# A change to a kernel

A Trainium2 kernel in raw Bass. Each change is traced through the code before it is run; then its result is given, and at the end why.

## The inputs

From the reference program:

~~~python
kernel_name = 'mk_gnn_ffn_d1_gnn_r16_d39c63'
~~~

The reference program's inputs, by name, type and shape:

~~~text
x: float32 [6250, 256]
src: int32 [100000]
dst: int32 [100000]
L0_gnn_W: float32 [256, 256]
L0_gnn_att_src: float32 [8, 32]
L0_gnn_att_dst: float32 [8, 32]
L0_gnn_bias: float32 [256]
L0_gnn_W_res: float32 [256, 256]
L0_gnn_ln1_g: float32 [256]
L0_gnn_ln1_b: float32 [256]
L0_gnn_ln2_g: float32 [256]
L0_gnn_ln2_b: float32 [256]
L0_gnn_ffn_w1: float32 [256, 1024]
L0_gnn_ffn_b1: float32 [1024]
L0_gnn_ffn_w2: float32 [1024, 256]
L0_gnn_ffn_b2: float32 [256]
L0_ffn_Wr: float32 [256, 8]
L0_ffn_br: float32 [8]
L0_ffn_ln_g: float32 [8, 256]
L0_ffn_ln_b: float32 [8, 256]
L0_ffn_W1: float32 [8, 256, 1024]
L0_ffn_b1: float32 [8, 1024]
L0_ffn_W2: float32 [8, 1024, 256]
L0_ffn_b2: float32 [8, 256]
~~~

## The kernel

This version passes the check below. Parts that the changes do not touch are left out, as marked.

~~~python
from contextlib import ExitStack
import concourse.bass as bass
from concourse import mybir
F32 = mybir.dt.float32
I32 = mybir.dt.int32
BF16 = mybir.dt.bfloat16
U32 = mybir.dt.uint32
F32R = mybir.dt.float32r
ALU = mybir.AluOpType
ACT = mybir.ActivationFunctionType
AX = mybir.AxisListType
P = 128
BIG = 1.0e30
EPS = 1e-5
SLOPE = 0.2
def build(nc, x, src, dst, gW, att_src, att_dst, g_bias, gW_res, ln1_g, ln1_b, ln2_g, ln2_b,
          f_w1, f_b1, f_w2, f_b2, Wr, br, ln_g, ln_b, W1, b1, W2, b2, out):
    N, D = x.shape
    HEADS, HD = att_src.shape
    HID = f_w1.shape[1]
    E = Wr.shape[1]
    KC = D // P
    MC = HID // P
    NT = -(-N // P)
    NB = -(-NT // 4)
    EB = 256
    NEB = dst.shape[0] // EB
    WIN = NT + 1
    GS = 8
    NG = -(-(NEB + NT - 1) // GS)
    NSTEP = NG * GS
    NK = -(-NSTEP // P)
    GT = 2 * GS
    HC = HD + 1
    AGG = HEADS * HC
    ROW = AGG + HEADS
    WROW = ROW + HEADS
# ... lines 38 to 40 left out
    CAP = -(-N // SLOT) * SLOT + SLOT
# ... lines 42 to 46 left out
    with ctx:
        pe, dve, act, pool, sp = nc.tensor, nc.vector, nc.scalar, nc.gpsimd, nc.sync
        def sem(name):
            return ctx.enter_context(nc.semaphore(name))
# ... lines 51 to 71 left out
        PIECE = 512
        NPIECE = 2 * WSZ // PIECE
        split_w = dram("split_w", [E + 1, 2, 2, P, WSZ])
        bank = [ctx.enter_context(nc.psum_tensor(f"bank{i}", [P, 512], F32)) for i in range(8)]
        def keep(name, shape, dt=F32):
            return ctx.enter_context(nc.sbuf_tensor(name, shape, dt))
# ... lines 78 to 81 left out
        ones = keep("ones", [P, P])
# ... lines 83 to 94 left out
        win_mem = keep("win_mem", [P, WIN * WROW])
        win = cut(win_mem, 0, WIN, WROW)
        early = ExitStack()
        def sb1(name, shape, dt=F32):
            return early.enter_context(nc.sbuf_tensor(name, shape, dt))
        OH0 = NGB * GT * ROW
        OT0 = OH0 + 2 * GT * P
        edge_mem = sb1("edge_mem", [P, OT0 + 2 * GT * P])
        def part(offset, *shape):
            return cut(edge_mem, offset, *shape)
        def half_part(offset):
            return part(offset, GT * P // 2).bitcast(BF16).rearrange("p (t n) -> p t n", n=P)
        gath = [part(i * GT * ROW, GT, ROW) for i in range(NGB)]
        onehot = [part(OH0 + i * GT * P, GT, P) for i in range(2)]
        onehot16 = [half_part(OT0 + i * GT * P // 2) for i in range(2)]
        onehot_t = [half_part(OT0 + (2 + i) * GT * P // 2) for i in range(2)]
        o = 2 * GT * ROW
        xs = [part(o + i * 4 * D, 4, D) for i in range(3)]
        o += 12 * D
        xnT = [part(o + i * KC * 512, KC, 512) for i in range(2)]
        o += 2 * KC * 512
        Wc = part(o, KC, D + 2 * HEADS)
        o += KC * (D + 2 * HEADS)
        att = part(o, 2, D)
        att_tmp = part(o + 2 * D, D)
        assert o + 3 * D <= OH0 and KC * P == D
        src_col = sb1("src_col", [P, NK * P, 2], I32)
        dst_col = sb1("dst_col", [P, NK * P, 2])
        last_col = sb1("last_col", [P, NK * P, 2])
# ... lines 124 to 129 stand in the diff
        Wres = sb1("Wres", [P, KC, D])
        bias_row = sb1("bias_row", [1, D])
        xn_in, res_out = [[sb1(f"{n}{i}", [P, D]) for i in range(2)] for n in ("xn_in", "res_out")]
        PB0 = OH0
        first = part(PB0, NEB).bitcast(I32)
        first_w = part(PB0 + 400, NEB)
        iota_b = part(PB0 + 800, 400).bitcast(I32)
        le = part(PB0 + 1200, NEB)
        rows_i = part(PB0 + 1600, NK, EB).bitcast(I32)
        rows_s = part(PB0 + 1600 + NK * EB, NK, EB)
        rows_d = part(PB0 + 1600 + 2 * NK * EB, NK, EB + 2)
# ... lines 141 to 146 stand in the diff
        kcol = sb1("kcol", [P, NK], I32)
        iota_col = sb1("iota_col", [P, 1])
        tk_i = sb1("tk_i", [P, NK], I32)
        iota_i = part(OT0 + 2 * GT * P - P, P).bitcast(I32)
        seg_new = [sb1(f"seg_new{i}", [HEADS * GS, EB]) for i in range(2)]
        seg_last = [sb1(f"seg_last{i}", [HEADS * GS, EB]) for i in range(2)]
        seg_max = sb1("seg_max", [HEADS * GS, EB])
        asrc = sb1("asrc", [P, 2, GS, HEADS])
        cand = sb1("cand", [P, 2, GS, 3, HEADS + 1], BF16)
# ... lines 156 to 161 stand in the diff
        max_sum = sb1("max_sum", [P, GS, HEADS + 1])
        rest = sb1("rest", [P, GS, 2 * HEADS])
        shift0 = sb1("shift0", [P, GS, HEADS])
        absent = sb1("absent", [P, GS])
        exponent = sb1("exponent", [P, GT + GS, HEADS])
        score, scale_arg = exponent[:, 0:GT, :], exponent[:, GT:GT + GS, :]
        piece_full = [sb1(f"piece_full{i}", [P, PIECE]) for i in range(2)]
        piece_hi, piece_lo = ([sb1(f"piece_{n}{i}", [P, PIECE], F32R) for i in range(2)] for n in ("hi", "lo"))
# ... lines 170 to 185 left out
        def sb2(name, shape, dt=F32):
            return middle.enter_context(nc.sbuf_tensor(name, shape, dt))
        BUF = GT * ROW
# ... lines 189 to 227 left out
        def sb3(name, shape, dt=F32):
            return late.enter_context(nc.sbuf_tensor(name, shape, dt))
# ... lines 230 to 253 left out
        pool_const, dve_const, dve_step, act_step, pool_step = (
            sem(n) for n in ("pool_const", "dve_const", "dve_step", "act_step", "pool_step"))
# ... lines 256 to 259 left out
        x_turned, xnT_ready = sem("x_turned"), sem("xnT_ready")
        h_made, h_kept, table_written = sem("h_made"), sem("h_kept"), sem("table_written")
        turned_stored = [sem(f"turned_stored{i}") for i in range(2)]
        res_consts, res_made, res_kept = sem("res_consts"), sem("res_made"), sem("res_kept")
        xn_loaded, residual_written = [[sem(f"{n}{i}") for i in range(2)] for n in ("xn_loaded", "residual_written")]
# ... lines 265 to 270 stand in the diff
        seg_loaded = [sem(f"seg_loaded{i}") for i in range(2)]
        oh_ready, oht_ready, oh_wide = sem("oh_ready"), sem("oht_ready"), sem("oh_wide")
        oht_step = sem("oht_step")
        places_loaded = [sem(f"places_loaded{i}") for i in range(2)]
        asrc_ready, asrc_turned = sem("asrc_ready"), sem("asrc_turned")
# ... lines 276 to 279 left out
        scale_taken, parts_ready = sem("scale_taken"), sem("parts_ready")
# ... lines 281 to 286 left out
        def nodes_sp():
# ... lines 288 to 290 left out
            for s, vec in enumerate((att_src, att_dst)):
                sp.dma_start(att[:, s, :], vec.rearrange("h d -> (h d)").unsqueeze(0).to_broadcast([P, D])).then_inc(const_loaded, 16)
# ... lines 293 to 312 left out
        def store_table(b):
            n = tiles_of(b)
            sp.wait_ge(h_kept, 4 * b + n)
            sp.wait_ge(win_set, 2)
            sp.dma_start(node_table[rows_of(b), :].rearrange("(t p) c -> p t c", p=P),
                         win[:, 4 * b:4 * b + n, 0:ROW]).then_inc(table_written, 16)
# ... lines 319 to 321 left out
        def load_x(b):
# ... lines 323 to 329 left out
            if n > 1:
                sp.dma_start(buf[:, 0:n - 1, :], x[4 * b * P:(NT - 1) * P, :].rearrange("(t p) d -> p t d", p=P)).then_inc(x_loaded[b % 3], 16)
            sp.dma_start(buf[0:last_rows, n - 1, :], x[(NT - 1) * P:N, :]).then_inc(x_loaded[b % 3], 16)
# ... lines 333 to 335 left out
        def step(ins):
            ins.then_inc(dve_step, 1)
            dve_steps[0] += 1
            return dve_steps[0]
# ... lines 340 to 355 left out
        def nodes_dve():
# ... lines 357 to 361 left out
            dve.memset(win[:, :, 0:AGG].rearrange("p w (h c) -> p w h c", c=HC)[:, :, :, HD:HC], 1.0).then_inc(win_set, 1)
            dve.wait_ge(win_set, 1)
            dve.memset(win[:, NT, :], 0.0).then_inc(win_set, 1)
# ... lines 365 to 393 left out
        def node_stats(b):
# ... lines 395 to 403 left out
            dve.tensor_scalar(mv[:, 0:n, 1], mv[:, 0:n, 1], 1.0 + EPS, EPS * EPS, ALU.mult, ALU.add).then_inc(stats_ready, 1)
# ... lines 405 to 411 left out
        def nodes_pool():
            pool.memset(ident[:, :], 0.0).then_inc(pool_const, 1)
            pool.memset(ones[:, :], 1.0).then_inc(pool_const, 1)
# ... lines 415 to 419 left out
            pool.iota(fill_id[:, :], pattern=[[1, 2]], base=NT * P, channel_multiplier=2).then_inc(pool_const, 1)
# ... lines 421 to 431 left out
        def nodes_pe():
            pe.wait_ge(pool_const, 7)
            for i in range(NB + 2):
# ... lines 435 to 444 left out
                if i >= 2:
# ... lines 446 to 448 left out
                    for j in range(tiles_of(b)):
                        w = 4 * b + j
                        if w >= 3:
                            pe.wait_ge(h_kept, w - 2)
# ... lines 453 to 456 left out
        def nodes_act():
            for i in range(NB + 2):
# ... lines 459 to 469 left out
                if i >= 2:
                    b = i - 2
                    act.wait_ge(win_set, 2)
                    for j in range(tiles_of(b)):
# ... lines 474 to 477 left out
                        act.copy(win[:, w, AGG:WROW], bank[2 + w % 3][:, D:D + 2 * HEADS]).then_inc(h_kept, 1)
        dst_rows = dst.rearrange("(b e) -> b e", e=EB)
        src_rows = src.rearrange("(b e) -> b e", e=EB)
        COLS = (7, 8, 10)
# ... lines 482 to 496 left out
        def prep_pool(i):
# ... lines 498 to 500 left out
            if i in GATHER_AT:
                pool.wait_ge(steps_located, 1)
                half = -(-NK // 2)
                for c in (range(half), range(half, NK))[GATHER_AT.index(i)]:
                    at = bass.IndirectOffsetOnAxis(ap=tk_i[:, c:c + 1], axis=0)
                    pool.indirect_dma_start(rows_i[:, c, :], None, dst_rows, at).then_inc(rows_gathered, 16)
                    pool.indirect_dma_start(rows_s[:, c, :].bitcast(I32), None, src_rows, at).then_inc(rows_gathered, 16)
        def prep_pe(i):
            if i == 0:
                pe.wait_ge(firsts_ready, 1)
                pe.wait_ge(pool_const, 7)
                pe.matmul(bank[7][:, 0:NEB], ones[0:1, :], first_w[0:1, :], start=True, stop=True).then_inc(firsts_spread, 1)
            if i == 4:
                pe.wait_ge(steps_located, 2)
# ... lines 515 to 520 stand in the diff
                else:
                    pe.wait_ge(src_as_float, 1)
                at = COLS.index(i)
                for j in range(2):
                    if at >= 1:
                        pe.wait_ge(cols_copied, 2 * (at - 1) + j + 1)
                    for c in range(NK):
                        source = (src_f[:, c, j * P:(j + 1) * P], rows_d[:, c, 1 + j * P:1 + (j + 1) * P],
                                  rows_n[:, c, j * P:(j + 1) * P])[at]
                        ins = pe.transpose(bank[5 + j][:, c * P:(c + 1) * P], source, ident[:, :])
                    ins.then_inc(cols_turned, 1)
        def prep_dve(i):
            if i == 0:
# ... lines 534 to 537 left out
                t = step(dve.tensor_scalar(first_w[0:1, :], first[0:1, :], float(NT - 1), None, ALU.min))
# ... lines 539 to 541 left out
                dve.tensor_tensor(first_w[0:1, :], first_w[0:1, :], iota_b[0:1, 0:NEB], ALU.add).then_inc(firsts_ready, 1)
            if i in COUNT_AT:
# ... lines 544 to 549 left out
                for c in (range(half), range(half, NK))[COUNT_AT.index(i)]:
                    t = step(dve.tensor_scalar(le, bank[7][:, 0:NEB], kf[:, c:c + 1], None, ALU.is_le))
                    dve.wait_ge(dve_step, t)
                    t = step(dve.tensor_reduce(tf[:, c:c + 1], le, AX.X, ALU.add))
                    dve.wait_ge(dve_step, t)
            if i == COUNT_AT[1]:
                t = step(dve.tensor_scalar(tf, tf, -1.0, None, ALU.add))
                dve.wait_ge(dve_step, t)
                dve.tensor_copy(tk_i[:, :], tf).then_inc(steps_located, 1)
                t = step(dve.tensor_tensor(wf, kf, tf, ALU.subtract))
                dve.wait_ge(dve_step, t)
                dve.tensor_scalar(kf, wf, float(P), None, ALU.mult).then_inc(steps_located, 1)
                dve.wait_ge(steps_located, 2)
# ... lines 563 to 570 stand in the diff
                for k in range(1, GS):
                    t = step(dve.tensor_single_scalar(win_delta[:, :, k], win_delta[:, :, k], 3 + 3 * k, ALU.logical_shift_left))
# ... lines 573 to 578 stand in the diff
                dve.wait_ge(dve_step, t)
                for c in range(NK):
                    t = step(dve.tensor_scalar(rows_d[:, c, 1:EB + 1], rows_i[:, c, :], kf[:, c:c + 1], None, ALU.subtract))
                dve.wait_ge(dve_step, t)
                dve.tensor_copy(src_f, rows_s.bitcast(I32)).then_inc(src_as_float, 1)
                dve.tensor_copy(rows_p, rows_d[:, :, 1:EB + 1]).then_inc(places_made, 1)
                for c in range(NK):
                    t = step(dve.tensor_tensor(rows_n[:, c, :], rows_d[:, c, 1:EB + 1], rows_d[:, c, 0:EB], ALU.not_equal))
                dve.wait_ge(dve_step, t)
                dve.tensor_scalar(rows_n, rows_n, -BIG, None, ALU.mult).then_inc(new_ready, 1)
            if i in COLS:
                target = (src_col, dst_col, last_col)[COLS.index(i)]
                for j in range(2):
                    dve.wait_ge(cols_turned, 2 * COLS.index(i) + j + 1)
                    dve.tensor_copy(target[:, :, j], bank[5 + j][:, 0:NK * P]).then_inc(cols_copied, 1)
            if i == 9:
                dve.wait_ge(steps_stored, 16)
                for c in range(NK):
                    ins = dve.tensor_tensor(rows_n[:, c, :], rows_d[:, c, 1:EB + 1], rows_d[:, c, 2:EB + 2], ALU.not_equal)
                ins.then_inc(last_ready, 1)
        b_asrc, b_cand = bank[0], bank[0]
        EW, MW = 3 * 2 * HEADS, 3 * (HEADS + 1)
        E_CUT = 512 // EW
        edge_banks = ((bank[1], 0, 0, E_CUT), (bank[7], 0, E_CUT, GT))
        MS0 = (GT - E_CUT) * EW
        assert MS0 + GS * MW <= 512
# ... lines 605 to 628 left out
        def load_piece(i):
            e, which, q = piece_at(i)
            columns = (HID, D)[which]
            whole, part = (1, columns // PIECE) if columns >= PIECE else (PIECE // columns, 1)
            at, width = q // part * whole, min(columns, PIECE)
            if i >= 2:
                sp.wait_ge(piece_low, i - 1)
            sp.dma_start(piece_full[i % 2][:, :].rearrange("p (k c) -> p k c", k=whole),
                         W_pieces[which][e][:, at:at + whole, q % part * width:(q % part + 1) * width]).then_inc(piece_loaded[i % 2], 16)
# ... lines 638 to 647 left out
        def high_piece(i):
# ... lines 649 to 652 left out
            act.copy(piece_hi[i % 2][:, :], piece_full[i % 2][:, :]).then_inc(piece_high, 1)
# ... lines 654 to 677 left out
        def edges_sp():
            sp.dma_start(br_b[:, :], br.unsqueeze(0).to_broadcast([P, E])).then_inc(small_loaded, 16)
# ... lines 680 to 691 left out
            sp.dma_start(bias_row[:, :], g_bias.unsqueeze(0)).then_inc(res_consts, 16)
# ... lines 693 to 699 left out
            for g in range(NG):
# ... lines 701 to 707 left out
                sp.dma_start(seg_new[g % 2][:, :], step_new[r, :].unsqueeze(1).to_broadcast([GS, HEADS, EB])).then_inc(seg_loaded[g % 2], 16)
                sp.dma_start(seg_last[g % 2][:, :], step_last[r, :].unsqueeze(1).to_broadcast([GS, HEADS, EB])).then_inc(seg_loaded[g % 2], 16)
                if g >= 2:
                    sp.wait_ge(edge_vals, g - 1)
                sp.dma_start(onehot_t[g % 2].rearrange("p t n -> p (t n)"),
                             step_place[r, :].rearrange("k e -> (k e)").unsqueeze(0).to_broadcast([P, GS * EB])).then_inc(places_loaded[g % 2], 16)
                next_residual(g - 2)
            next_residual(NG - 2)
            next_residual(NG - 1)
# ... lines 717 to 723 left out
        def next_residual(w):
            if 0 <= w < NT:
                store_residual(w)
                if w + 2 < NT:
                    load_xn(w + 2)
        def residual_product(w):
# ... lines 730 to 736 left out
            pe.matmul(b_res, ones[0:1, :], bias_row[0:1, :], start=False, stop=True).then_inc(res_made, 1)
        def keep_residual(w):
            act.wait_ge(res_made, w + 1)
            if w >= 2:
# ... lines 741 to 746 stand in the diff
            act.wait_ge(place_rows_stored, 16)
            for g in range(-1, NG + 1):
                n = g + 1
                if n < NG:
# ... lines 751 to 754 left out
                    act.copy(asrc[:, :, :, :], gb[:, :, :, AGG:ROW].rearrange("p k j h -> p j k h")).then_inc(asrc_ready, 1)
# ... lines 756 to 764 left out
                    act.activation(o16, o16, ACT.Relu, scale=-1.0, bias=ones[:, 0:1]).then_inc(oh_ready, 1)
                    oht = onehot_t[n % 2].rearrange("p t n -> p (t n)")
                    act.wait_ge(places_loaded[n % 2], 16 * (n // 2 + 1))
                    act.activation(oht, oht, ACT.Abs, scale=-1.0, bias=iota_col[:, 0:1]).then_inc(oht_step, 1)
                    for i in pieces_of(n):
                        high_piece(i)
                    act.wait_ge(oht_step, n + 1)
                    act.activation(oht, oht, ACT.Relu, scale=-1.0, bias=ones[:, 0:1]).then_inc(oht_ready, 1)
                if 0 <= g - 1 < NT:
                    keep_residual(g - 1)
                if n < NG:
                    values = b_cand[:, EB:EB + P].rearrange("p (j k h) -> p j k h", j=2, k=GS)
                    if n >= 1:
                        act.wait_ge(maxima_made, n)
                    act.copy(cand[:, :, :, 0, HEADS:HEADS + 1],
                             last_col[:, n * GS:(n + 1) * GS, :].rearrange("p k j -> p j k").unsqueeze(3))
                    act.wait_ge(cand_turned, n + 1)
                    act.copy(cand[:, :, :, 0, 0:HEADS], values).then_inc(cand_high, 1)
                if 0 <= g < NG:
                    act.wait_ge(scale_taken, g + 1)
# ... lines 785 to 789 left out
                if n < NG:
                    act.wait_ge(cand_left, n + 1)
                    act.copy(cand[:, :, :, 1, 0:HEADS], cand_rest[:, :, :, :]).then_inc(cand_middle, 1)
                if 0 <= g < NG:
                    act.wait_ge(oh_ready, g + 1)
# ... lines 795 to 800 stand in the diff
            pe.wait_ge(h_kept, NT)
            pe.wait_ge(xnT_ready, KC * NB)
            pe.wait_ge(dve_const, 3)
            for g in range(-1, NG + 1):
                n = g + 1
                if g >= 1:
                    for k in range(GS):
                        sum_step(g - 1, k)
                        if k == 1 and g - 1 < NT:
                            residual_product(g - 1)
                if n < NG:
# ... lines 812 to 817 left out
                if 0 <= g < NG:
# ... lines 819 to 844 left out
        def sum_step(g, k):
            at = g * GS + k
            pe.wait_ge(weighted, NM * g + piece_of(2 * k + 1) + 1)
            pe.wait_ge(oh_wide, g + 1)
            if at >= 3:
                pe.wait_ge(added, at - 2)
            for j in range(2):
                ins = pe.matmul(bank[4 + at % 3][:, 0:AGG], onehot[g % 2][:, 2 * k + j, :], gath[g % NGB][:, 2 * k + j, 0:AGG],
                                start=(j == 0), stop=(j == 1))
            ins.then_inc(summed, 1)
        def edges_dve():
            words = {}
            def window(g, k):
                if g not in words:
                    words[g] = dve.value_load(win_word[0:1, g:g + 1], min_val=0, max_val=(1 << 27) - 1)
                w = words[g] & 63
                if k:
                    w = w + ((words[g] >> (3 + 3 * k)) & 7)
                return nc.s_assert_within(w, 0, WIN - 1, skip_runtime_bounds_check_because="a step's window is at most WIN - 1")
            def node_chain(g):
                ms = max_sum[:, :, :]
                window(g, 0)
                dve.wait_ge(maxima_made, g + 1)
                dve.tensor_reduce(ms, b_ms.rearrange("p (k i c) -> p k c i", i=3, c=HEADS + 1), AX.X, ALU.add).then_inc(maxima_read, 1)
# ... lines 869 to 894 stand in the diff
                t = step(dve.scalar_tensor_tensor(shift0[:, :, :], old[:, :, 0:HEADS], SLOPE, old[:, :, 0:HEADS], ALU.mult, ALU.max))
                yield
                dve.wait_ge(dve_step, t)
                t = step(dve.tensor_copy(parts[:, :, 0, :], nodeval[:, :, :]))
                if g >= 1:
                    dve.wait_ge(weights_ready, g)
                dve.tensor_tensor(scale_arg, shift0[:, :, :], nodeval[:, :, HEADS:2 * HEADS], ALU.subtract).then_inc(scale_taken, 1)
                yield
                dve.wait_ge(dve_step, t)
                t = step(dve.tensor_tensor(rest[:, :, :], nodeval[:, :, :], parts[:, :, 0, :], ALU.subtract))
                yield
                dve.wait_ge(dve_step, t)
                t = step(dve.tensor_copy(parts[:, :, 1, :], rest[:, :, :]))
                yield
                dve.wait_ge(dve_step, t)
                dve.tensor_tensor(parts[:, :, 2, :], rest[:, :, :], parts[:, :, 1, :], ALU.subtract).then_inc(parts_ready, 1)
            def messages(g, m):
                first_, end = PIECES_M[m]
                r = slice(first_, end)
                rows_ = gath[g % NGB][:, r, 0:AGG].rearrange("p t (h c) -> p t h c", c=HC)
# ... lines 915 to 920 stand in the diff
            for g in range(-1, NG + 1):
                n = g + 1
                if g >= 0:
                    small = node_chain(g) if g < NG else iter(())
                    next(small, None)
                    for k in range(GS if g >= 1 else 0):
                        p, at = g - 1, (g - 1) * GS + k
# ... lines 928 to 930 left out
                        w = window(p, k)
                        acc = win[:, w, 0:AGG]
                        acc_h = acc.rearrange("p (h c) -> p h c", c=HC)
                        dve.wait_ge(weights_ready, p + 1)
                        if at:
                            dve.wait_ge(added, at)
                        t_scaled = step(dve.tensor_tensor(acc_h, acc_h, scale[:, k, :].unsqueeze(2).to_broadcast([P, HEADS, HC]), ALU.mult))
                        next(small, None)
                        dve.wait_ge(dve_step, t_scaled)
                        dve.wait_ge(summed, at + 1)
                        dve.tensor_tensor(acc, acc, bank[4 + at % 3][:, 0:AGG], ALU.add).then_inc(added, 1)
# ... lines 942 to 944 left out
                if n < NG:
# ... lines 946 to 951 left out
                    dve.tensor_tensor_scan(seg_max[:, :], seg_new[n % 2][:, :], b_asrc[0:HEADS * GS, 0:EB], -BIG, ALU.add, ALU.max).then_inc(scanned, 1)
                    dve.wait_ge(scanned, n + 1)
                    dve.tensor_tensor(seg_max[:, :], seg_max[:, :], seg_last[n % 2][:, :], ALU.mult).then_inc(masked, 1)
# ... lines 955 to 1028 left out
        def layer_sp():
            pieces_stored(sp, N_PIECES)
            sp.wait_ge(summed, GS * (NG - 3))
            for i, to in enumerate((fw1_hi, fw1_lo)):
                sp.dma_start(to.rearrange("p a b -> p (a b)").bitcast(F32), split_w[E, 0, i, :, :]).then_inc(w1_loaded, 16)
            sp.wait_ge(summed, GS * (NG - 2))
            for i, to in enumerate((fw2_hi, fw2_lo)):
                sp.dma_start(to.rearrange("p a b -> p (a b)").bitcast(F32), split_w[E, 1, i, :, :]).then_inc(w2_loaded, 16)
            sp.wait_ge(summed, GS * (NG - 1))
            sp.dma_start(g2_row, ln2_g.unsqueeze(0).to_broadcast([P, D])).then_inc(layer_vectors, 16)
# ... lines 1039 to 1041 left out
            sp.wait_ge(added, GS * NG)
            sp.dma_start(cst, f_b2.unsqueeze(0).to_broadcast([P, D])).then_inc(layer_vectors, 16)
            sp.dma_start(ln2_b_row, ln2_b.unsqueeze(0).to_broadcast([P, D])).then_inc(layer_vectors, 16)
            sp.wait_ge(filling_ready, 1)
            sp.dma_start(out[NT * P:, :].rearrange("(p i) c -> p i c", i=2), filling[:, :, 0:D]).then_inc(filled_sp, 16)
# ... lines 1047 to 1056 left out
        def load_residual(b):
# ... lines 1058 to 1060 left out
            if b == 0:
                sp.wait_ge(residual_written[0], 16 * ((NT + 1) // 2))
                sp.wait_ge(residual_written[1], 16 * (NT // 2))
            sp.dma_start(res_in[i][:, 0:n, :], residual[batch_rows(b), :].rearrange("(t p) d -> p t d", p=P)).then_inc(res_loaded[i], 16)
        def load_rows(b):
# ... lines 1066 to 1072 left out
            if n > 1:
                sp.dma_start(x_in[i][:, 0:n - 1, :], x[tiles_before(b) * P:(NT - 1) * P, :].rearrange("(t p) d -> p t d", p=P)).then_inc(rows_loaded[i], 16)
            sp.dma_start(x_in[i][0:last_rows, n - 1, :], x[(NT - 1) * P:N, :]).then_inc(rows_loaded[i], 16)
        def row_loads(b):
            return 16 * (b // 2 + 1) + (16 if b == NB - 1 and batch_tiles(b) > 1 else 0)
        def layer_act():
            act.wait_ge(small_loaded, 16 * n_small)
            act.wait_ge(added, GS * NG)
# ... lines 1081 to 1124 left out
        def copy_zT(b):
# ... lines 1126 to 1128 left out
            for k in range(KC):
                act.wait_ge(z_turned, KC * b + k + 1)
                act.copy(zT[:, k, 0:n * P], z_bank(b, k)[:, 0:n * P]).then_inc(zT_ready, 1)
# ... lines 1132 to 1155 left out
        def layer_pool_program():
            pool.wait_ge(added, GS * NG)
# ... lines 1158 to 1160 left out
            pool.iota(ids[:, :], pattern=[[P, NT]], base=0, channel_multiplier=1).then_inc(layer_pool, 1)
# ... lines 1162 to 1181 left out
        def dispatch(b):
# ... lines 1183 to 1185 left out
            for j in range(batch_tiles(b)):
                w = tiles_before(b) + j
                r = P if w < NT - 1 else last_rows
                for s_ in range(2):
                    pool.indirect_dma_start(
                        expert_rows, bass.IndirectOffsetOnAxis(ap=pos[0:r, b % 2, j, s_:s_ + 1], axis=0),
                        win[0:r, w, 0:XROW], None).then_inc(dispatched[b % 2], 16)
        def layer_pe():
            pe.wait_ge(small_loaded, 16 * n_small)
            pe.wait_ge(added, GS * NG)
# ... lines 1196 to 1214 left out
        def hid_product(b, m):
            n, at = batch_tiles(b), MC * b + m
# ... lines 1217 to 1263 left out
        def logits(b):
# ... lines 1265 to 1267 left out
            for j in range(batch_tiles(b)):
                for k in range(KC):
                    ins = pe.matmul(bank[6][:, j * E:(j + 1) * E], zT[:, k, j * P:(j + 1) * P], wr_sb[:, k, :],
                                    start=(k == 0), stop=(k == KC - 1))
            ins.then_inc(logits_made, 1)
        def count_places(b):
# ... lines 1274 to 1277 left out
            for j in range(n):
                for i in range(j + 1):
                    pe.matmul(bank[6][:, j * E:(j + 1) * E], (tri16 if i == j else ones16)[:, :], both[:, i, :],
                              start=(i == 0), stop=(i == j))
            for i in range(n):
                ins = pe.matmul(bank[6][:, 4 * E:5 * E], ones16[:, :], both[:, i, :], start=(i == 0), stop=(i == n - 1))
            ins.then_inc(counted, 1)
        def layer_dve_program():
            dve.wait_ge(small_loaded, 16 * n_small)
            dve.wait_ge(added, GS * NG)
            pieces_stored(dve, N_PIECES)
            def v(ins):
                dve.wait_ge(dve_step, step(ins))
            def row_stats(b, which, first_, end):
                stats, mv, _ = norm_bufs[which]
                for j in range(first_, end):
                    t = step(dve.bn_stats(stats[:, j, :], rows[b % 4][:, j, :]))
                dve.wait_ge(dve_step, t)
# ... lines 1296 to 1299 left out
            def merge(b):
                n, i, r = batch_tiles(b), b % 2, rows[b % 4]
                wv = win[:, tiles_before(b):tiles_before(b) + n, 0:AGG].rearrange("p t (h c) -> p t h c", c=HC)
                rv = r[:, 0:n, :].rearrange("p t (h d) -> p t h d", d=HD)
                v(dve.reciprocal(rec[:, 0:n, :].unsqueeze(3), wv[:, :, :, HD:HC]))
# ... lines 1305 to 1307 left out
                v(dve.tensor_tensor(rv, wv[:, :, :, 0:HD], rec[:, 0:n, :].unsqueeze(3).to_broadcast([P, n, HEADS, HD]), ALU.mult))
                yield
                dve.wait_ge(res_loaded[i], 16 * (b // 2 + 1))
                dve.tensor_tensor(r[:, 0:n, :], r[:, 0:n, :], res_in[i][:, 0:n, :], ALU.add).then_inc(res_used, 1)
                dve.wait_ge(res_used, b + 1)
                yield
# ... lines 1314 to 1316 left out
                dve.tensor_scalar(var, var, EPS, None, ALU.add).then_inc(m_stats, 1)
                yield
            def merge_scale(b):
# ... lines 1320 to 1322 left out
                dve.scalar_tensor_tensor(m_nm[:, 0:n], mv[:, 0:n, 0], -1.0, rstd[:, 0:n], ALU.mult, ALU.mult).then_inc(m_scaled, 1)
            def z_statistics(b, i):
# ... lines 1325 to 1329 left out
                dve.tensor_scalar(z_arg[:, 0, first_:end], var, EPS, None, ALU.add).then_inc(z_stats, 1)
                dve.tensor_scalar(z_arg[:, 1, first_:end], var, 1.0 + EPS, EPS * EPS, ALU.mult, ALU.add).then_inc(z_stats, 1)
            def z_scale(b, i):
# ... lines 1333 to 1335 left out
                dve.scalar_tensor_tensor(z_nm[:, :, first_:end], mu.unsqueeze(1).to_broadcast([P, 2, end - first_]), -1.0, z_rs[:, :, first_:end],
                                         ALU.mult, ALU.mult).then_inc(z_scaled, 1)
            def base(b):
# ... lines 1339 to 1345 left out
                dve.tensor_tensor(r, r, x_in[i][:, 0:n, :], ALU.add).then_inc(base_ready, 1)
# ... lines 1347 to 1353 left out
            def add_ff(b, j):
# ... lines 1355 to 1359 left out
                dve.tensor_tensor(r, r, bank[4 + j % 2][:, 0:D], ALU.add).then_inc(x1_ready, 1)
            def gates_shift(b):
# ... lines 1362 to 1364 left out
                dve.tensor_tensor(p, bank[6][:, 0:n * E].rearrange("p (t e) -> p t e", e=E),
                                  br_b[:, :].unsqueeze(1).to_broadcast([P, n, E]), ALU.add).then_inc(logits_read, 1)
                dve.wait_ge(logits_read, b + 1)
                v(dve.tensor_reduce(tok[:, 0, 0:n], p, AX.X, ALU.max))
                dve.tensor_tensor(p, p, tok[:, 0, 0:n].unsqueeze(2).to_broadcast([P, n, E]), ALU.subtract).then_inc(probs_shifted, 1)
# ... lines 1370 to 1382 left out
            def gates_rows(b):
# ... lines 1384 to 1392 left out
                dve.tensor_tensor(both[:, 0:n, :], s2[:, :, 0, :], s2[:, :, 1, :], ALU.add).then_inc(both_ready, 1)
# ... lines 1394 to 1398 left out
                dve.tensor_copy(win[:, w0:w0 + n, D:D + 1].bitcast(I32), ids[:, w0:w0 + n].unsqueeze(2)).then_inc(gated, 1)
                dve.wait_ge(gated, b + 1)
            def places(b):
# ... lines 1402 to 1406 left out
                dve.tensor_tensor(filled[:, :], filled[:, :], bank[6][:, 4 * E:5 * E], ALU.add).then_inc(places_read, 1)
# ... lines 1408 to 1414 left out
            def setup():
                dve.wait_ge(layer_pool, 5)
                dve.tensor_copy(tri16[:, :], tri[:, :]).then_inc(layer_dve, 1)
                dve.tensor_copy(ones16[:, :], ones[:, :]).then_inc(layer_dve, 1)
                dve.tensor_scalar(filled[:, :], iota_row[:, 0:E], float(CAP), None, ALU.mult).then_inc(layer_dve, 1)
# ... lines 1420 to 1482 left out
        def layer_ended(eng):
# ... lines 1484 to 1489 left out
            eng.wait_ge(ff_made, NT)
# ... lines 1491 to 1499 left out
        def experts_sp():
            sp.wait_ge(slots_ready, 1)
            for e in range(1, E, 2):
                at = sp.value_load(fill_at[0:1, e:e + 1], min_val=0, max_val=E * CAP)
                sp.dma_start(expert_rows[bass.ds(at, SLOT), :].rearrange("(p i) c -> p i c", i=2), filling[:, :, :]).then_inc(filled_sp, 16)
# ... lines 1505 to 1535 left out
            for j in range(NS + 3):
# ... lines 1537 to 1546 left out
                if j == 0:
                    sp.dma_start(b2_b, b2.rearrange("e d -> (e d)").unsqueeze(0).to_broadcast([P, E * D]).rearrange("p (e d) -> p e d", d=D)).then_inc(b2_loaded, 16)
# ... lines 1549 to 1553 left out
        def experts_dve():
# ... lines 1555 to 1582 left out
            dve.tensor_tensor(slot_i[:, 2, 2:NS], se[:, 2:NS], se[:, 0:NS - 2], ALU.not_equal).then_inc(slots_ready, 1)
# ... lines 1584 to 1586 left out
            def take(j):
# ... lines 1588 to 1598 left out
                dve.tensor_copy(slot_gate[:, j % NTB, :].unsqueeze(2), xmeta[j % 3][:, :, bass.ds(e + 1, 1)]).then_inc(tok_taken, 1)
# ... lines 1600 to 1611 left out
            def result(j):
                if j == 0:
                    dve.wait_ge(b2_loaded, 16)
                for t in range(2):
# ... lines 1616 to 1619 left out
                    dve.tensor_tensor(y, bank[5 + t][:, 0:D], b2_b[:, expert[j], :], ALU.add).then_inc(y_read, 1)
                    dve.wait_ge(y_read, 2 * j + t + 1)
                    dve.tensor_scalar(y, y, slot_gate[:, j % NTB, t:t + 1], None, ALU.mult).then_inc(y_ready, 1)
# ... lines 1623 to 1635 left out
        def experts_act():
            act.wait_ge(slots_ready, 1)
            for e in range(0, E, 2):
                at = act.value_load(fill_at[0:1, e:e + 1], min_val=0, max_val=E * CAP)
                act.dma_start(expert_rows[bass.ds(at, SLOT), :].rearrange("(p i) c -> p i c", i=2), filling[:, :, :]).then_inc(filled_act, 16)
# ... lines 1641 to 1654 left out
            for j in range(NS + 2):
                jt, jf = j - 1, j - 2
                for m in range(MC):
                    if 0 <= jf < NS:
                        at = (MC // 2) * jf + m // 2
                        act.wait_ge(ehid_made, MC * jf + m + 1)
                        if at >= 2 and m % 2 == 0:
                            act.wait_ge(ehid_low_done, at - 1)
# ... lines 1663 to 1669 left out
        def experts_pool():
            layer_ended(pool)
            for js in range(NS):
# ... lines 1673 to 1675 left out
                for t in range(2):
                    pool.indirect_dma_start(
                        out, bass.IndirectOffsetOnAxis(ap=slot_tok[:, js % NTB, t:t + 1], axis=0), yout[js % 3][:, t, :], None,
                        compute_op=ALU.add).then_inc(slot_added, 16)
        def experts_pe():
            layer_ended(pe)
            for j in range(NS + 3):
                jf, js = j - 2, j - 3
                if 0 <= jf < NS:
# ... lines 1685 to 1687 left out
                    for m in range(MC):
                        at = MC * jf + m
                        if at >= 4:
                            pe.wait_ge(gelu_done, at - 3)
# ... lines 1692 to 1758 left out
~~~

## The check

Each version is built for the chip and then run in the instruction-level simulator with its race detector on. The run must end, and the outputs must be finite and agree with the reference within bounds. A version can fail by a data race, a semaphore race, a deadlock, NaN or inf, wrong values, a read of memory that it has not written, or a refusal by the build. The simulator fills memory that was never written with NaN and refuses most reads of bytes that still belong to an earlier tile.

## Change 1, to the kernel above

~~~diff
--- before.py
+++ after.py
@@ -124,6 +124,7 @@
         win_row = sb1("win_row", [1, NSTEP], I32)
         win_delta = sb1("win_delta", [1, NG, GS], I32)
         win_word = sb1("win_word", [1, NG], I32)
+        reset = sb1("reset", [P, NG, GS])
         g1 = sb1("g1", [P, 2, KC])
         node_sum = [[sb1(f"node_{name}{i}", shape) for name, shape in (("stats", [P, 4, 6]), ("mv", [P, 4, 2]), ("root", [P, 4]))]
                     for i in range(2)]
@@ -141,6 +142,9 @@
         rows_n = part(PB0 + 1600 + 3 * NK * EB + 16, NK, EB)
         rows_p = part(PB0 + 1600 + 4 * NK * EB + 16, NK * EB // 2).bitcast(BF16).rearrange("p (c e) -> p c e", e=EB)
         assert PB0 + 1600 + 4 * NK * EB + 16 + NK * EB // 2 <= OT0 + 2 * GT * P - P
+        win_f = part(PB0, 800)[0:1, 0:NSTEP]
+        reset_row = part(PB0 + 800, 800)[0:1, 0:NSTEP]
+        assert NSTEP <= 800
         src_f = rows_i[:, :, :].bitcast(F32)
         count = sb1("count", [P, 4 * 5])
         kf, tf, wf = count[:, 0:NK], count[:, NK:2 * NK], count[:, 2 * NK:3 * NK]
@@ -156,6 +160,8 @@
         cand_rest = sb1("cand_rest", [P, 2, GS, HEADS])
         old = sb1("old", [P, GS, 2 * HEADS])
         newm = sb1("newm", [P, GS, HEADS])
+        found, running = sb1("found", [P, HEADS, GS + 1]), sb1("running", [P, HEADS, GS + 1])
+        topm, reset_wide = sb1("topm", [P, GS, HEADS]), sb1("reset_wide", [P, HEADS, GS + 1])
         nodeval = sb1("nodeval", [P, GS, 2 * HEADS])
         parts = sb1("parts", [P, GS, 3, 2 * HEADS], BF16)
         edge_sum = sb1("edge_sum", [P, GT, 2 * HEADS])
@@ -265,6 +271,8 @@
         prep_loaded, steps_located, win_spread = sem("prep_loaded"), sem("steps_located"), sem("win_spread")
         firsts_ready, firsts_spread = sem("firsts_ready"), sem("firsts_spread")
         rows_gathered, new_ready, last_ready = sem("rows_gathered"), sem("new_ready"), sem("last_ready")
+        resets_made, resets_spread, resets_kept = sem("resets_made"), sem("resets_spread"), sem("resets_kept")
+        old_read = sem("old_read")
         steps_stored, places_made, place_rows_stored = sem("steps_stored"), sem("places_made"), sem("place_rows_stored")
         cols_turned, cols_copied, src_as_float = sem("cols_turned"), sem("cols_copied"), sem("src_as_float")
         gathered = [sem(f"gathered{i}") for i in range(NGB)]
@@ -515,6 +523,9 @@
                 for c in range(NK):
                     ins = pe.matmul(bank[7][0:1, c * P:(c + 1) * P], wf[:, c:c + 1], ident[:, :], start=True, stop=True)
                 ins.then_inc(win_spread, 1)
+            if i == 11:
+                pe.wait_ge(resets_made, 1)
+                pe.matmul(bank[7][:, 0:NSTEP], ones[0:1, :], reset_row[0:1, :], start=True, stop=True).then_inc(resets_spread, 1)
             if i in COLS:
                 if i == COLS[2]:
                     pe.wait_ge(last_ready, 1)
@@ -563,8 +574,14 @@
             if i == 9:
                 wr = win_row[:, :].rearrange("o (g k) -> o g k", k=GS)
                 dve.wait_ge(win_spread, 1)
+                step(dve.tensor_copy(win_f[:, :], bank[7][0:1, 0:NSTEP]))
                 t = step(dve.tensor_copy(win_row[:, :], bank[7][0:1, 0:NSTEP]))
                 dve.wait_ge(dve_step, t)
+                t = step(dve.tensor_tensor(reset_row[:, 1:NSTEP], win_f[:, 1:NSTEP], win_f[:, 0:NSTEP - 1], ALU.not_equal))
+                dve.wait_ge(dve_step, t)
+                t = step(dve.tensor_scalar(reset_row[:, 1:NSTEP], reset_row[:, 1:NSTEP], -BIG, None, ALU.mult))
+                dve.wait_ge(dve_step, t)
+                dve.memset(reset_row[:, 0:1], -BIG).then_inc(resets_made, 1)
                 t = step(dve.tensor_tensor(win_delta[:, :, 1:GS], wr[:, :, 1:GS], wr[:, :, 0:1].to_broadcast([1, NG, GS - 1]), ALU.subtract))
                 t = step(dve.tensor_copy(win_word[:, :], wr[:, :, 0]))
                 dve.wait_ge(dve_step, t)
@@ -573,6 +590,9 @@
                     dve.wait_ge(dve_step, t)
                     t = step(dve.tensor_tensor(win_word[:, :], win_word[:, :], win_delta[:, :, k], ALU.bitwise_or))
                     dve.wait_ge(dve_step, t)
+            if i == 12:
+                dve.wait_ge(resets_spread, 1)
+                dve.tensor_copy(reset[:, :, :].rearrange("p g k -> p (g k)"), bank[7][:, 0:NSTEP]).then_inc(resets_kept, 1)
             if i == 6:
                 dve.wait_ge(rows_gathered, 16 * 2 * NK)
                 t = step(dve.memset(rows_d[:, :, :], -1.0e6))
@@ -741,6 +761,23 @@
                 act.wait_ge(residual_written[w % 2], 16 * (w // 2))
             act.copy(res_out[w % 2][:, :], b_res).then_inc(res_kept, 1)
         def edges_act():
+            words = {}
+            def window(g, k):
+                if g not in words:
+                    words[g] = act.value_load(win_word[0:1, g:g + 1], min_val=0, max_val=(1 << 27) - 1)
+                w = words[g] & 63
+                if k:
+                    w = w + ((words[g] >> (3 + 3 * k)) & 7)
+                return nc.s_assert_within(w, 0, WIN - 1, skip_runtime_bounds_check_because="a step's window is at most WIN - 1")
+            def read_old(g):
+                if g >= 1:
+                    act.wait_ge(scale_taken, g)
+                act.copy(reset_wide[:, :, 1:GS + 1], reset[:, g, :].unsqueeze(1).to_broadcast([P, HEADS, GS]))
+                for k in range(GS):
+                    ins = act.copy(old[:, k, :], win[:, window(g, k), AGG:WROW])
+                ins.then_inc(old_read, 1)
+            act.wait_ge(h_kept, NT)
+            act.wait_ge(resets_kept, 1)
             act.wait_ge(cols_copied, 2 * 3)
             act.wait_ge(new_ready, 1)
             act.wait_ge(steps_stored, 32)
@@ -795,6 +832,8 @@
                     if g >= 2:
                         act.wait_ge(summed, GS * (g - 2) + GS)
                     act.copy(onehot[g % 2], onehot16[g % 2]).then_inc(oh_wide, 1)
+                if n < NG:
+                    read_old(n)
         def edges_pe():
             pe.wait_ge(edge_setup, 1)
             pe.wait_ge(cols_copied, 2 * 3)
@@ -869,26 +908,32 @@
                 dve.wait_ge(maxima_read, g + 1)
                 t = step(dve.tensor_scalar(absent[:, :], ms[:, :, HEADS], BIG, -BIG, ALU.mult, ALU.add))
                 dve.wait_ge(dve_step, t)
-                t = step(dve.tensor_tensor(newm[:, :, :], ms[:, :, 0:HEADS], absent[:, :].unsqueeze(2).to_broadcast([P, GS, HEADS]), ALU.add))
-                dve.wait_ge(dve_step, t)
-                for k in range(GS):
-                    w = window(g, k)
-                    if k:
-                        dve.wait_ge(dve_step, t)
-                    t = step(dve.tensor_copy(old[:, k, :], win[:, w, AGG:WROW]))
-                    yield
-                    dve.wait_ge(dve_step, t)
-                    t = step(dve.tensor_tensor(win[:, w, AGG:ROW], win[:, w, AGG:ROW], newm[:, k, :], ALU.max))
-                    yield
+                if g >= 1:
+                    step(dve.tensor_copy(found[:, :, 0:1], running[:, :, GS:GS + 1]))
+                t = step(dve.tensor_tensor(found[:, :, 1:GS + 1].rearrange("p h k -> p k h"), ms[:, :, 0:HEADS],
+                                           absent[:, :].unsqueeze(2).to_broadcast([P, GS, HEADS]), ALU.add))
+                yield
+                dve.wait_ge(dve_step, t)
+                dve.wait_ge(old_read, g + 1)
+                t = step(dve.tensor_tensor_scan(running[:, :, :].rearrange("p h k -> p (h k)"), reset_wide[:, :, :].rearrange("p h k -> p (h k)"),
+                                                found[:, :, :].rearrange("p h k -> p (h k)"), -BIG, ALU.add, ALU.max))
+                yield
+                dve.wait_ge(dve_step, t)
+                run_k = running[:, :, :].rearrange("p h k -> p k h")
+                step(dve.tensor_tensor(newm[:, :, :], run_k[:, 0:GS, :], reset[:, g, :].unsqueeze(2).to_broadcast([P, GS, HEADS]), ALU.add))
+                t = step(dve.tensor_tensor(topm[:, :, :], run_k[:, 1:GS + 1, :], old[:, :, 0:HEADS], ALU.max))
+                yield
+                dve.wait_ge(dve_step, t)
+                t = step(dve.tensor_tensor(old[:, :, 0:HEADS], old[:, :, 0:HEADS], newm[:, :, :], ALU.max))
+                yield
                 dve.wait_ge(dve_step, t)
                 if g >= 1:
                     dve.wait_ge(edge_vals, g)
-                step(dve.tensor_tensor(newm[:, :, :], newm[:, :, :], old[:, :, 0:HEADS], ALU.max))
                 t = step(dve.tensor_copy(nodeval[:, :, 0:HEADS], old[:, :, HEADS:2 * HEADS]))
                 yield
                 dve.wait_ge(dve_step, t)
-                for m in (newm[:, :, :], old[:, :, 0:HEADS]):
-                    t = step(dve.tensor_tensor(m, m, nodeval[:, :, 0:HEADS], ALU.add))
+                step(dve.tensor_tensor(newm[:, :, :], topm[:, :, :], nodeval[:, :, 0:HEADS], ALU.add))
+                t = step(dve.tensor_tensor(old[:, :, 0:HEADS], old[:, :, 0:HEADS], nodeval[:, :, 0:HEADS], ALU.add))
                 yield
                 dve.wait_ge(dve_step, t)
                 step(dve.scalar_tensor_tensor(nodeval[:, :, HEADS:2 * HEADS], newm[:, :, :], SLOPE, newm[:, :, :], ALU.mult, ALU.max))
@@ -915,6 +960,8 @@
                 dve.wait_ge(weights_ready, g + 1)
                 dve.tensor_tensor(rows_, rows_, wgt[:, r, :].unsqueeze(3).to_broadcast([P, end - first_, HEADS, HC]), ALU.mult).then_inc(weighted, 1)
             dve.memset(cand[:, :, :, 1:3, HEADS:HEADS + 1], 0.0).then_inc(edge_setup, 1)
+            step(dve.memset(reset_wide[:, :, 0:1], -BIG))
+            step(dve.memset(found[:, :, 0:1], -BIG))
             dve.wait_ge(table_written, n_table)
             dve.wait_ge(steps_stored, 32)
             dve.wait_ge(dve_step, dve_steps[0])
~~~

### Trace

1. The hunks in order.
 - Hunk 1: new `reset` [P, NG, GS] in SBUF.
 - Hunk 2: `win_f` over floats PB0..PB0+800 and `reset_row` over PB0+800..PB0+1600, one partition each.
 - Hunk 3: `found`, `running`, `reset_wide` [P, HEADS, GS+1] and `topm` [P, GS, HEADS].
 - Hunk 4: semaphores `resets_made`, `resets_spread`, `resets_kept`, `old_read`.
 - Hunk 5: PE at i == 11 spreads `reset_row` into `bank[7][:, 0:NSTEP]`.
 - Hunk 6: DVE at i == 9 makes `win_f` and `reset_row`.
 - Hunk 7: DVE at i == 12 copies bank 7 into `reset`.
 - Hunks 8 and 9: ACT gets `window`, `read_old` and two waits, and calls `read_old(n)` at the end of each trip.
 - Hunk 10: `node_chain` replaces its loop over k by one scan, and no longer writes `win[:, w, AGG:ROW]`.
 - Hunk 11: two DVE memsets of column 0.

2. Does the aliased region collide with live data? `first` and `first_w` lie at PB0 and PB0+400, `iota_b` at PB0+800, `le` at PB0+1200, and `rows_i` starts at PB0+1600, where `reset_row` ends. PE reads `first_w` at i == 0 and increments `firsts_spread` with the same matmul; its result in bank 7 is what `le` is computed from. Each `le` use is followed by `dve.wait_ge(dve_step, t)`, and `steps_located` 2 precedes the PE product that gives `win_spread`, on which i == 9 waits. The old contents are dead. The region is later `onehot[0]`, written by `act.copy(onehot[g % 2], ...)`. ACT has by then passed `act.wait_ge(resets_kept, 1)`, which follows PE's read of `reset_row`. Closed.

3. Is every element of `reset_row` written? The compare and the multiply cover 1:NSTEP, the memset covers 0:1. `resets_made` sits on the memset, which is issued after a wait on the multiply. `win_f` is filled over 0:NSTEP from bank 7, and the wait on the later t counts both copies. The compare reads `win_f` and writes another range. PE therefore reads complete data.

4. Bank 7. PE overwrites it at i == 11 only after `resets_made`, hence after both DVE reads. DVE reads it at i == 12 after `resets_spread`. The next visible writers are the edge and maxima products. Maxima of group 0 need `cand_high` and `cand_middle` from ACT, which waits for `resets_kept` before its loop. Thus no PE write overlaps the DVE read. The passing version already holds bank 7 from i = 4 to the read at i = 9. The matmul has K = 1 and NSTEP columns. The existing `bank[7][0:1, c*P:(c+1)*P]` product covers NK*P >= NSTEP columns of the same bank, so the width fits 512.

5. Do trips 11 and 12 exist? The calls of `prep_pe` and `prep_dve` are in lines left out. The node loops are `range(NB + 2)`, and COLS already needs i = 10. If only 11 or 12 trips ran, `resets_kept` would stay 0 and ACT would hang. The printed lines show no such limit. This stays an open risk and not a finding.

6. `win_word` on ACT. DVE's last OR is followed by a wait on its step, then comes the i == 12 copy with `resets_kept`. ACT's `value_load` follows that wait. The window columns AGG:WROW come from ACT's own copies, for which `h_kept` NT is awaited, and from the memset of window NT behind `win_set` 2. DVE now writes only `win[:, w, 0:AGG]` while ACT reads AGG:WROW, so the bytes are disjoint. Closed.

7. `old` and `reset_wide` between groups. At n = 1 ACT waits for `scale_taken` 1. In chain 0 the last read of `old` is the `shift0` instruction. DVE waits for its t before issuing the subtract that increments `scale_taken`. The scan that reads `reset_wide` finished earlier. In the other direction, chain g waits for `old_read` g + 1 before the scan. One increment hangs on the last of eight copies, and the Trainium skill's TensorEngine page states ACT is strict FIFO, which orders the start at least. Does completion follow too? ACT's earlier copy of `last_col` into `cand`, without an increment, is likewise covered by `cand_high`. That comparison alone proves little, but all nine instructions run in one ACT pipeline at one element per cycle, and the final copy writes after the others. No reordering is visible.

8. Deadlock by counting. Trip g = -1: ACT calls `read_old(0)` with no `scale_taken` wait, giving `old_read` 1. DVE trip 0 needs 1. In trip 5, ACT waits for `scale_taken` 6, then calls `read_old(6)`, whose wait for 6 is already met, giving 7; DVE chain 6 needs 7. ACT's trip 5 needs DVE trip 5 and PE sums up to group 4 only. At g = NG-1, n = NG makes no call, and the last chain needs NG, which trip NG-2 gave. No cycle.

9. The scan's arithmetic. With op0 add and op1 max, as in the existing `seg_max` scan, state = max(state + reset_wide, found). At (h, 0), `reset_wide` is -BIG, so the state becomes the carry from `running[:, :, GS]`, or -BIG in group 0. At k + 1 the state is kept when reset is 0 and dropped when it is -BIG. `newm` = running[k] + reset[k] is the maximum before step k in the same window, and `topm` uses running[k+1] for the one after. Both are then maximised with the initial value in `old`. The old code built exactly these two from `win`. Steps of one window must be adjacent: the window is k minus t, and t is a count of block starts no greater than k, so step by step either the block or the window advances. Values stay near -2e30 at lowest, finite in fp32. Who else reads the maxima in `win[:, w, AGG:ROW]`? The printed `merge` reads only 0:AGG.

10. Hazards on `found` and `running`. The carry copy reads `running` and the write of `found[1:]` follows; the later t is awaited before the scan overwrites `running`, and the count needs the copy too. `newm` and `topm` are both covered by the next wait. `found[:, :, 0]` and `reset_wide[:, :, 0]` are set before `dve.wait_ge(dve_step, dve_steps[0])`. DVE's read of `reset` comes after `old_read`, hence after `resets_kept`. `nodeval` keeps its `edge_vals` wait.

11. Fewer yields make `scale_taken` arrive earlier inside the summing loop. Could ACT overwrite `scale` while group g - 1 still uses it? `scale_arg` and `score` share `exponent`, and the write of `scale_arg` waits for `weights_ready` g. The exponential itself is in lines left out. It also needs `score` of group g if taken over the joint tile, which the layout suggests. No printed line shows an early overwrite. The chain's remainder must already have been drained at g = 0, where the loop has no trips.

12. Operands and space. ACT and DVE take strided and broadcast SBUF reads, the scan operands are flat full tiles, and no new PSUM write comes from a narrow dtype. With NSTEP at most 512, `reset` is at most 2 KiB per partition and the rest a few small tiles, so growth is small.

13. No fault follows from the printed lines. The riskiest new access is ACT's write of `old` for the next group, closed by `act.wait_ge(scale_taken, g)` and `dve.wait_ge(old_read, g + 1)`. What remains are the unseen calls for i = 12 and the unseen write of `scale`. The forecast is a pass.

Verdict before the run: it passes the check (chance of passing: 80 in 100).

### Result

The version passed the check. It also gave the right result on a Trainium2 chip.

## Why change 1 passed

A near version failed with a data race:

~~~text
RaceCondition: Single-core race (core 0)
WRITE(win_mem) without proper synchronization with prior op WRITE(win_mem) which is Activation instruction #179, but this WRITE is only synchronized with Activation instructions through #176.
Prior Instruction I-11191 : ACT TensorCopy wait:S[tops_made]>=1 out=[dt.float32@win_mem_set:R[Activation_tmp_11056][[14000, 128], [1, 8]]] in=[dt.float32@topm_set:[[64, 128], [1, 8]]] 
Current Instruction I-11192 : ACT TensorCopy out=[dt.float32@win_mem_set:R[Activation_tmp_11071][[14000, 128], [1, 8]]] in=[dt.float32@topm_set+8:[[64, 128], [1, 8]]] 
~~~

From that version to this one (the hunks that bear on the fault; 4 others are left out):

~~~diff
--- before.py
+++ after.py
@@ -582,5 +582,5 @@
                 t = step(dve.tensor_scalar(reset_row[:, 1:NSTEP], reset_row[:, 1:NSTEP], -BIG, None, ALU.mult))
                 dve.wait_ge(dve_step, t)
-                dve.memset(reset_row[:, :].rearrange("o (g k) -> o g k", k=GS)[:, :, 0], -BIG).then_inc(resets_made, 1)
+                dve.memset(reset_row[:, 0:1], -BIG).then_inc(resets_made, 1)
                 t = step(dve.tensor_tensor(win_delta[:, :, 1:GS], wr[:, :, 1:GS], wr[:, :, 0:1].to_broadcast([1, NG, GS - 1]), ALU.subtract))
                 t = step(dve.tensor_copy(win_word[:, :], wr[:, :, 0]))
@@ -773,14 +773,8 @@
                 if g >= 1:
                     act.wait_ge(scale_taken, g)
-                    act.wait_ge(tops_kept, g)
-                act.copy(reset_wide[:, :, :], reset[:, g, :].unsqueeze(1).to_broadcast([P, HEADS, GS]))
+                act.copy(reset_wide[:, :, 1:GS + 1], reset[:, g, :].unsqueeze(1).to_broadcast([P, HEADS, GS]))
                 for k in range(GS):
                     ins = act.copy(old[:, k, :], win[:, window(g, k), AGG:WROW])
                 ins.then_inc(old_read, 1)
-            def keep_tops(g):
-                act.wait_ge(tops_made, g + 1)
-                for k in range(GS):
-                    ins = act.copy(win[:, window(g, k), AGG:ROW], topm[:, k, :])
-                ins.then_inc(tops_kept, 1)
             act.wait_ge(h_kept, NT)
             act.wait_ge(resets_kept, 1)
@@ -814,6 +808,4 @@
                     act.wait_ge(oht_step, n + 1)
                     act.activation(oht, oht, ACT.Relu, scale=-1.0, bias=ones[:, 0:1]).then_inc(oht_ready, 1)
-                if 0 <= g < NG - 1:
-                    keep_tops(g)
                 if 0 <= g - 1 < NT:
                     keep_residual(g - 1)
@@ -917,5 +909,7 @@
                 t = step(dve.tensor_scalar(absent[:, :], ms[:, :, HEADS], BIG, -BIG, ALU.mult, ALU.add))
                 dve.wait_ge(dve_step, t)
-                t = step(dve.tensor_tensor(found[:, :, :].rearrange("p h k -> p k h"), ms[:, :, 0:HEADS],
+                if g >= 1:
+                    step(dve.tensor_copy(found[:, :, 0:1], running[:, :, GS:GS + 1]))
+                t = step(dve.tensor_tensor(found[:, :, 1:GS + 1].rearrange("p h k -> p k h"), ms[:, :, 0:HEADS],
                                            absent[:, :].unsqueeze(2).to_broadcast([P, GS, HEADS]), ALU.add))
                 yield
@@ -927,12 +921,9 @@
                 dve.wait_ge(dve_step, t)
                 run_k = running[:, :, :].rearrange("p h k -> p k h")
-                t = step(dve.tensor_tensor(newm[:, 1:GS, :], run_k[:, 0:GS - 1, :],
-                                           reset[:, g, 1:GS].unsqueeze(2).to_broadcast([P, GS - 1, HEADS]), ALU.add))
+                step(dve.tensor_tensor(newm[:, :, :], run_k[:, 0:GS, :], reset[:, g, :].unsqueeze(2).to_broadcast([P, GS, HEADS]), ALU.add))
+                t = step(dve.tensor_tensor(topm[:, :, :], run_k[:, 1:GS + 1, :], old[:, :, 0:HEADS], ALU.max))
                 yield
-                dve.tensor_tensor(topm[:, :, :], run_k, old[:, :, 0:HEADS], ALU.max).then_inc(tops_made, 1)
-                yield
-                dve.wait_ge(dve_step, t)
-                dve.wait_ge(tops_made, g + 1)
-                t = step(dve.tensor_tensor(old[:, 1:GS, 0:HEADS], old[:, 1:GS, 0:HEADS], newm[:, 1:GS, :], ALU.max))
+                dve.wait_ge(dve_step, t)
+                t = step(dve.tensor_tensor(old[:, :, 0:HEADS], old[:, :, 0:HEADS], newm[:, :, :], ALU.max))
                 yield
                 dve.wait_ge(dve_step, t)
~~~

The old loop carried each window's maximum through `win[:, w, AGG:ROW]`. The easiest place to break is its replacement, above all when a window continues from one group into the next.

The near version had ACT write the maxima back in `keep_tops`: `act.copy(win[:, window(g, k), AGG:ROW], topm[:, k, :])` for each k, with no wait between the copies. Several steps can share a window, so two of these copies can write the same bytes. The message names two such copies: sources `topm_set` and `topm_set+8`, both with output to `win_mem_set` at a register offset. The second is "only synchronized with Activation instructions through #176", while the first is #179. The rule comes from the message: queue order on ACT does not count as synchronisation for overlapping writes.

This version has no such write. `step(dve.tensor_copy(found[:, :, 0:1], running[:, :, GS:GS + 1]))` carries the maximum inside DVE, and only `reset_row[:, 0:1]` is forced to `-BIG`, so a window that spans groups keeps its maximum. The next `dve.wait_ge(dve_step, t)` orders that carry before the scan rewrites `running`. ACT only reads AGG:WROW of `win` in this phase and writes disjoint slices `old[:, k, :]`. Each window's start value therefore stays intact in `win`, and `topm` and `newm` are maximised with it.

The trace in hindsight. The forecast was right. Steps 9 and 10 decided it, with step 6: the scan and its carry reproduce the two maxima, and no engine writes AGG:WROW of `win` in the printed edge code. 

Step 7 rested partly on a guess about completion order ("No reordering is visible"); the pass shows that the single `old_read` increment on the last copy satisfies the checker for DVE's wait, while the near run shows that queue order on ACT does not order overlapping ACT writes among themselves. Step 4 leaned on unprinted waits for the candidates. Steps 5 and 11 left doubts over left-out lines. The result settles both for this run: trips 11 and 12 exist, and `scale` is not overwritten early. Step 13 named `old` as the riskiest access, though the cross-group maximum was the nearer danger.

To carry over. When a per-step update of a register-indexed buffer moves to another engine or becomes a scan, check whether two steps can pick the same index with no wait between their writes, and whether the carry across groups is ordered before its source is rewritten.
